# Last-step schedule: reordered column parts, part loads split across two queues, and regrouped row sums

A Trainium2 kernel in raw Bass, reviewed for correctness before it was run.

## The reference

~~~python
import numpy as np
import jax
import jax.numpy as jnp
def _softmax(x, axis=-1):
    return jax.nn.softmax(x, axis=axis)
def _gelu(x):
    return jax.nn.gelu(x, approximate=True)
def _silu(x):
    return jax.nn.silu(x)
def _sigmoid(x):
    return jax.nn.sigmoid(x)
def _layernorm(x, axis=-1, eps=1e-05):
    m = jnp.mean(x, axis=axis, keepdims=True)
    v = jnp.var(x, axis=axis, keepdims=True)
    return (x - m) / jnp.sqrt(v + eps)
def _scatter_add(tgt, idx, src, axis=0):
    return tgt.at[idx].add(src)
def _segment_sum(src, seg, n):
    return jax.ops.segment_sum(src, seg, n)
kernel_name = 'mk_rec_standalone_d1_rec_r8_07ea0b'
def setup_inputs(seed: int=0):
    np.random.seed(seed)
    _w = jnp.asarray
    def _rec_inputs():
        import jax
        import jax.numpy as jnp
        _rk = jax.random.key(seed)
        r_inputs = jax.random.uniform(jax.random.fold_in(_rk, 1), (1024, 12500), jnp.float32, 0.0, 1)
        return r_inputs
    r_inputs = _rec_inputs()
    def _L0_rec_setup():
        import jax, jax.numpy as jnp
        import numpy as np
        BATCH = 256
        BUCKETS = 12500
        DIM = 64
        key = jax.random.key(seed)
        k1, k2 = jax.random.split(key)
        inputs = jax.random.uniform(k1, (BATCH, BUCKETS), dtype=jnp.float32)
        embeddings = jax.random.normal(k2, (BUCKETS, DIM), dtype=jnp.float32)
        return {'inputs': inputs, 'embeddings': embeddings}
    _L0_rec_all = _L0_rec_setup()
    _L0_rec_in = {k: v for k, v in _L0_rec_all.items() if k in ('embeddings',)}
    del _L0_rec_all
    return {'r_inputs': r_inputs, 'L0_rec_embeddings': _L0_rec_in['embeddings']}
def reference(r_inputs, L0_rec_embeddings):
    import jax
    import jax.numpy as jnp
    def _L0_rec_ref(inputs, embeddings):
        import jax, jax.numpy as jnp
        import numpy as np
        BATCH = 256
        BUCKETS = 12500
        DIM = 64
        out = jnp.matmul(inputs, embeddings)
        s = jnp.sum(inputs, axis=-1, keepdims=True)
        out = jnp.where(s > 0, out / s, jnp.zeros_like(out))
        return out
    y = _L0_rec_ref(r_inputs, L0_rec_embeddings)
    return y
_drawn_inputs = setup_inputs
def setup_inputs(seed=0):
    import zlib
    import numpy as np
    out = dict(_drawn_inputs(seed))
    spreads = {}
    factors = {}
    for name, (base, spread) in spreads.items():
        noise = np.random.default_rng([zlib.crc32(name.encode()), seed]).standard_normal(out[name].shape)
        drawn = base * np.exp(spread * noise) if base else spread * noise
        out[name] = jnp.asarray(drawn.astype(out[name].dtype))
    for name, factor in factors.items():
        out[name] = (out[name] * factor).astype(out[name].dtype)
    return out
~~~

## The kernel before

This version passed the check below.

~~~python
import concourse.bass as bass
from concourse import mybir
from contextlib import ExitStack
def rec_kernel(nc: bass.Bass, x: bass.AP, emb: bass.AP, out: bass.AP):
    fp32 = mybir.dt.float32
    bf16 = mybir.dt.bfloat16
    u32 = mybir.dt.uint32
    ALU = mybir.AluOpType
    ACT = mybir.ActivationFunctionType
    AX = mybir.AxisListType
    BATCH, BUCKETS = x.shape
    DIM = emb.shape[1]
    P = 128
    ROWS = 32
    QUARTERS = P // ROWS
    QCOLS = BUCKETS // QUARTERS
    PAIR = 2 * ROWS
    PAIRS = 7
    CHUNKS = 2 * PAIRS
    COLS = PAIRS * PAIR
    STEPS = -(-QCOLS // COLS)
    LAST = STEPS - 1
    LAST_COLS = QCOLS - LAST * COLS
    LAST_FULL = LAST_COLS // PAIR
    LAST_REST = LAST_COLS % PAIR
    TILES = 4
    GROUPS = BATCH // ROWS // TILES
    TROWS = GROUPS * ROWS
    LOOPED = 6
    PARTS = [(0, 3), (3, 5), (5, 7)]
    SLOTS = STEPS + 2
    assert LOOPED == LAST and LOOPED % 2 == 0 and QCOLS * QUARTERS == BUCKETS
    x_view = x.rearrange("(g r) (i k) -> i r g k", r=ROWS, i=QUARTERS)
    def emb_rows(i, start, pairs):
        a = i * QCOLS + start
        return emb[bass.ds(a, pairs * PAIR), :].rearrange("(q r t) d -> r q (t d)", r=ROWS, t=2)
    ctx = ExitStack()
    with ctx:
        def sb(name, shape, dt=fp32):
            return ctx.enter_context(nc.sbuf_tensor(name, shape, dt))
        def ps(name):
            return ctx.enter_context(nc.psum_tensor(name, [P, 512], fp32))
        def sem(name):
            return ctx.enter_context(nc.semaphore(name))
        x_all = sb("x_all", [P, TILES * GROUPS, COLS])
        xt = [x_all[:, GROUPS * k:GROUPS * (k + 1), :] for k in range(TILES)]
        tt = [sb(f"transposed{k}", [P, CHUNKS, TROWS]) for k in range(TILES)]
        et = [sb(f"emb{n}", [P, PAIRS, 2 * DIM]) for n in range(2)]
        e_last = sb("emb_last", [P, PAIRS, 2 * DIM])
        dump = sb("dump", [P, GROUPS, COLS], bf16)
        table_dump = sb("table_dump", [P, 1])
        partial = sb("partial_sums", [P, SLOTS, TILES * GROUPS])
        quarter_sums = sb("quarter_sums", [P, TILES * GROUPS])
        ident = sb("ident", [P, P])
        fold = sb("fold", [P, ROWS])
        zeros = sb("zeros", [P, TROWS], bf16)
        acc_sb = [sb(f"acc_sb{h}", [P, TROWS]) for h in range(2)]
        rowsum = sb("rowsum", [P, TILES * 2])
        inverse = sb("inverse", [P, TILES * 2])
        positive = sb("positive", [P, TILES * 2], u32)
        scaled = sb("scaled", [P, 4, 2, DIM])
        result = sb("result", [P, 4, 2, DIM])
        acc = [ps(f"acc{h}") for h in range(2)]
        sum_ps = [ps(f"sum_ps{h}") for h in range(2)]
        flip = [ps(f"flip{h}") for h in range(2)]
        x_landed = [[sem(f"x_landed{q}_{k}") for k in range(TILES)] for q in range(2)]
        part_landed = [[sem(f"part_landed{h}_{m}") for m in range(len(PARTS))] for h in range(2)]
        e_landed = [sem(f"e_landed{n}") for n in range(2)]
        e_last_landed = sem("e_last_landed")
        tile_transposed = sem("tile_transposed")
        tile_summed = sem("tile_summed")
        half_multiplied = [sem(f"half_multiplied{h}") for h in range(2)]
        zeros_ready = sem("zeros_ready")
        pads_ready = sem("pads_ready")
        pad_cleared = sem("pad_cleared")
        ident_zeroed = sem("ident_zeroed")
        ident_ready = sem("ident_ready")
        fold_ready = sem("fold_ready")
        quarters_ready = sem("quarters_ready")
        sums_folded = sem("sums_folded")
        scale_ready = sem("scale_ready")
        sums_copied = sem("sums_copied")
        part_summed = sem("part_summed")
        acc_copied = [sem(f"acc_copied{h}") for h in range(2)]
        flipped = sem("flipped")
        slots_zeroed = sem("slots_zeroed")
        result_zeroed = sem("result_zeroed")
        scaled_ready = sem("scaled_ready")
        result_ready = sem("result_ready")
        stored = sem("stored")
        block = ctx.enter_context(nc.Block())
        LOWER, UPPER = (1, 0), (2, 3)
        def tile_landed(eng, k, done):
            eng.wait_ge(x_landed[0][k], done)
            eng.wait_ge(x_landed[1][k], done)
        def held(eng, value):
            return value if isinstance(value, int) else eng.snap(value)
        def load_x(eng, quarters, k, start, cols=COLS):
            for i in quarters:
                eng.dma_start(xt[k][ROWS * i:ROWS * (i + 1), :, 0:cols],
                              x_view[i, :, GROUPS * k:GROUPS * (k + 1), bass.ds(start, cols)]
                              ).then_inc(x_landed[quarters is UPPER][k], 16)
        def part_cols(m):
            q0, q1 = PARTS[m]
            return q0 * PAIR, min(q1 * PAIR, LAST_COLS)
        def load_part(eng, h, m):
            c0, c1 = part_cols(m)
            g = slice(2 * GROUPS * h, 2 * GROUPS * (h + 1))
            for i in range(QUARTERS):
                eng.dma_start(x_all[ROWS * i:ROWS * (i + 1), g, c0:c1],
                              x_view[i, :, g, LAST * COLS + c0:LAST * COLS + c1]
                              ).then_inc(part_landed[h][m], 16)
        FIRST_END, MIDDLE_END = part_cols(0)[1], part_cols(1)[1]
        ACT_SUMS = [(0, 1, 0, LAST, 0, MIDDLE_END),
                    (0, 2, 1, LAST, 0, LAST_COLS),
                    (1, 0, 2, LAST, 0, FIRST_END),
                    (1, 1, 3, LAST, 0, MIDDLE_END),
                    (1, 1, 2, LAST + 1, FIRST_END, MIDDLE_END)]
        DVE_SUMS = [[(0, LAST + 1)],
                    [(2, LAST + 2), (3, LAST + 1)]]
        def load_e(eng, n, start):
            for i in reversed(range(QUARTERS)):
                eng.dma_start(et[n][ROWS * i:ROWS * (i + 1), :, :],
                              emb_rows(i, start, PAIRS)).then_inc(e_landed[n], 16)
        def load_e_last(eng):
            eng.wait_ge(pads_ready, 1)
            for i in range(QUARTERS):
                p = ROWS * i
                start = LAST * COLS
                eng.dma_start(e_last[p:p + ROWS, 0:LAST_FULL, :],
                              emb_rows(i, start, LAST_FULL)).then_inc(e_last_landed, 16)
                row = i * QCOLS + start + LAST_FULL * PAIR
                both = LAST_REST // 2
                eng.dma_start(e_last[p:p + both, LAST_FULL, :],
                              emb[row:row + 2 * both, :].rearrange("(r t) d -> r (t d)", t=2)
                              ).then_inc(e_last_landed, 16)
                if LAST_REST % 2:
                    eng.dma_start(e_last[p + both:p + both + 1, LAST_FULL, 0:DIM],
                                  emb[row + 2 * both:row + 2 * both + 1, :]).then_inc(e_last_landed, 16)
        def slot_free(eng, done):
            eng.wait_ge(tile_transposed, done)
            eng.wait_ge(tile_summed, done)
        def load_last_step(eng, parts):
            for h in range(2):
                slot_free(eng, 4 * (LAST - 1) + 2 * h + 2)
                for m in parts:
                    load_part(eng, h, m)
        E_LAST = 16 * QUARTERS * (2 + LAST_REST % 2)
        @block.sync
        def _(sp):
            load_x(sp, LOWER, 0, 0)
            load_e(sp, 0, 0)
            for k in range(1, TILES):
                load_x(sp, LOWER, k, 0)
            load_e_last(sp)
            def next_step(s, n):
                start = held(sp, (s + 1) * COLS)
                e_free = held(sp, s + 1)
                for k in range(TILES):
                    slot_free(sp, held(sp, 4 * s + k + 1))
                    load_x(sp, LOWER, k, start)
                    if k == 1:
                        sp.wait_ge(half_multiplied[1], e_free)
                        load_e(sp, 1 - n, start)
            with sp.Fori(0, LOOPED // 2 - 1, 1) as two:
                for n in range(2):
                    next_step(two * 2 + n, n)
            next_step(LAST - 2, 0)
            load_last_step(sp, (0, 1))
            out_view = out.rearrange("(h a u p) d -> p h u a d", h=2, a=2, u=2)
            for h in range(2):
                sp.wait_ge(result_ready, h + 1)
                for u in range(2):
                    sp.dma_start(out_view[:, h, u, :, :], result[:, 2 * h + u, :, :]).then_inc(stored, 16)
            sp.wait_ge(stored, 64)
        @block.scalar
        def _(act):
            def sum_columns(k, slot, c0, c1):
                for n in range(GROUPS):
                    last = nc.scalar.activation(dump[:, n, 0:c1 - c0], xt[k][:, n, c0:c1], ACT.Copy,
                                                accum_out=partial[:, bass.ds(slot, 1), GROUPS * k + n])
                last.then_inc(tile_summed, 1)
            act.wait_ge(zeros_ready, 1)
            nc.scalar.activation(table_dump[:], zeros[:, 0:1], ACT.Copy)
            with act.Fori(0, LOOPED, 1) as s:
                landed = held(act, 32 * (s + 1))
                for k in range(TILES):
                    done = held(act, 4 * s + k + 1)
                    tile_landed(act, k, landed)
                    sum_columns(k, s, 0, COLS)
                    act.wait_ge(tile_summed, done)
            act.wait_ge(slots_zeroed, 1)
            for n, (h, m, k, slot, c0, c1) in enumerate(ACT_SUMS):
                act.wait_ge(part_landed[h][m], 64)
                sum_columns(k, slot, c0, c1)
                act.wait_ge(tile_summed, 4 * LAST + 1 + n)
            act.wait_ge(half_multiplied[1], STEPS + 1)
            nc.scalar.copy(acc_sb[1][:], acc[1][:, 0:TROWS]).then_inc(acc_copied[1], 1)
        @block.gpsimd
        def _(pool):
            nc.gpsimd.memset(e_last[:, LAST_FULL, :], 0.0).then_inc(pads_ready, 1)
            for k in range(TILES):
                load_x(pool, UPPER, k, 0)
            nc.gpsimd.memset(zeros[:], 0.0).then_inc(zeros_ready, 1)
            nc.gpsimd.memset(partial[:, STEPS:, :], 0.0).then_inc(slots_zeroed, 1)
            nc.gpsimd.memset(result[:], 0.0).then_inc(result_zeroed, 1)
            nc.gpsimd.memset(ident[:], 0.0).then_inc(ident_zeroed, 1)
            pool.wait_ge(ident_zeroed, 1)
            nc.gpsimd.affine_select(out=ident[:], in_=ident[:], compare_op=ALU.not_equal, fill=1.0, base=0,
                                    pattern=[[-1, P]], channel_multiplier=1).then_inc(ident_ready, 1)
            with pool.Fori(0, LOOPED - 1, 1) as s:
                start = held(pool, (s + 1) * COLS)
                for k in range(TILES):
                    slot_free(pool, held(pool, 4 * s + k + 1))
                    load_x(pool, UPPER, k, start)
            load_last_step(pool, (2,))
        @block.vector
        def _(dve):
            def transpose_tile(k):
                nc.vector.transpose(
                    tt[k][:].rearrange("p j (n c) -> p n j c", c=ROWS),
                    xt[k].rearrange("p n (q r t) -> p (n q) t r", t=2, r=ROWS)).then_inc(tile_transposed, 1)
            def clear_pad(k):
                nc.vector.memset(xt[k][:, :, LAST_COLS:COLS], 0.0).then_inc(pad_cleared, 1)
            dve.wait_ge(ident_ready, 1)
            nc.vector.tensor_reduce(fold[:], ident[:].rearrange("p (i r) -> p r i", r=ROWS),
                                    AX.X, ALU.add).then_inc(fold_ready, 1)
            with dve.Fori(0, LOOPED, 1) as s:
                landed = held(dve, 32 * (s + 1))
                free = held(dve, s + 1)
                for k in range(TILES):
                    tile_landed(dve, k, landed)
                    if k % 2 == 0:
                        dve.wait_ge(half_multiplied[k // 2], free)
                    transpose_tile(k)
            def transpose_part(h, m):
                q0, q1 = PARTS[m]
                dve.wait_ge(part_landed[h][m], 64)
                if m == 0:
                    for k in (2 * h, 2 * h + 1):
                        nc.vector.memset(xt[k][:, :, LAST_COLS:COLS], 0.0).then_inc(pad_cleared, 1)
                    dve.wait_ge(half_multiplied[h], STEPS)
                    dve.wait_ge(pad_cleared, 2 * h + 2)
                for k in (2 * h, 2 * h + 1):
                    for t in range(2):
                        last = nc.vector.transpose(
                            tt[k][:, 2 * q0 + t:2 * q1:2, :].rearrange("p q (n c) -> p n q c", c=ROWS),
                            xt[k][:, :, q0 * PAIR:q1 * PAIR].rearrange("p n (q r t) -> p t n q r",
                                                                       t=2, r=ROWS)[:, t])
                    last.then_inc(tile_transposed, 1)
            def sum_last_part(h):
                c0, c1 = part_cols(2)
                for k, slot in DVE_SUMS[h]:
                    nc.vector.tensor_reduce(partial[:, slot, GROUPS * k:GROUPS * (k + 1)], xt[k][:, :, c0:c1],
                                            AX.X, ALU.add).then_inc(part_summed, 1)
            def sum_steps(h):
                g = slice(16 * h, 16 * h + 16)
                nc.vector.tensor_reduce(quarter_sums[:, g], partial[:, :, g].rearrange("p s g -> p g s"),
                                        AX.X, ALU.add).then_inc(quarters_ready, 1)
            def per_block(t, h):
                v = t[:, 4 * h:4 * h + 4].rearrange("p (a u) -> p u a", a=2)
                return v.unsqueeze(3).broadcast_to((P, 2, 2, DIM))
            def scales(h):
                b = slice(4 * h, 4 * h + 4)
                dve.wait_ge(sums_folded, h + 1)
                nc.vector.tensor_copy(rowsum[:, b], sum_ps[h][:, b]).then_inc(sums_copied, 1)
                dve.wait_ge(sums_copied, h + 1)
                nc.vector.tensor_scalar(positive[:, b], rowsum[:, b], 0.0, None, ALU.is_gt).then_inc(scale_ready, 1)
                nc.vector.reciprocal(inverse[:, b], rowsum[:, b]).then_inc(scale_ready, 1)
            def finish(h):
                blocks = slice(2 * h, 2 * h + 2)
                dve.wait_ge(scale_ready, 2 * h + 2)
                dve.wait_ge(flipped, h + 1)
                nc.vector.tensor_tensor(
                    scaled[:, blocks, :, :],
                    flip[h][:, 0:2 * P].rearrange("p (u a d) -> p u a d", u=2, a=2),
                    per_block(inverse, h), ALU.mult).then_inc(scaled_ready, 1)
                dve.wait_ge(scaled_ready, h + 1)
                if h == 0:
                    dve.wait_ge(result_zeroed, 1)
                nc.vector.copy_predicated(result[:, blocks, :, :], per_block(positive, h),
                                          scaled[:, blocks, :, :]).then_inc(result_ready, 1)
            for m in range(len(PARTS)):
                transpose_part(0, m)
            dve.wait_ge(slots_zeroed, 1)
            sum_last_part(0)
            transpose_part(1, 0)
            dve.wait_ge(half_multiplied[0], STEPS + 1)
            nc.vector.tensor_copy(acc_sb[0][:], acc[0][:, 0:TROWS]).then_inc(acc_copied[0], 1)
            transpose_part(1, 1)
            transpose_part(1, 2)
            dve.wait_ge(tile_summed, 4 * LAST + 2)
            dve.wait_ge(part_summed, 1)
            sum_steps(0)
            sum_last_part(1)
            dve.wait_ge(tile_summed, 4 * LAST + len(ACT_SUMS))
            dve.wait_ge(part_summed, 3)
            sum_steps(1)
            scales(0)
            finish(0)
            scales(1)
            finish(1)
        @block.tensor
        def _(pe):
            def multiply(h, e, chunks=range(CHUNKS), final=False):
                for j in chunks:
                    for a in range(2):
                        mm = nc.tensor.matmul(acc[h][64 * a:64 * a + 64, 0:TROWS],
                                              e[:, j // 2, DIM * (j % 2):DIM * (j % 2 + 1)],
                                              tt[2 * h + a][:, j, :],
                                              start=False, stop=final and j == CHUNKS - 1)
                return mm
            pe.wait_ge(zeros_ready, 1)
            for h in range(2):
                for a in range(2):
                    mm = nc.tensor.matmul(acc[h][64 * a:64 * a + 64, 0:TROWS], zeros[:, 0:DIM], zeros[:],
                                          start=True, stop=False)
                mm.then_inc(half_multiplied[h], 1)
            with pe.Fori(0, LOOPED // 2, 1) as two:
                for n in range(2):
                    pe.wait_ge(e_landed[n], 64 * two + 64)
                    for h in range(2):
                        pe.wait_ge(tile_transposed, 8 * two + (4 * n + 2 * h + 2))
                        multiply(h, et[n]).then_inc(half_multiplied[h], 1)
            def fold_sums(h):
                pe.wait_ge(quarters_ready, h + 1)
                by_part = quarter_sums[:].rearrange("p (b w) -> p w b", w=4)
                for w in range(4):
                    mm = nc.tensor.matmul(sum_ps[h][ROWS * w:ROWS * (w + 1), 4 * h:4 * h + 4], fold[:],
                                          by_part[:, w, 4 * h:4 * h + 4], start=True, stop=True)
                mm.then_inc(sums_folded, 1)
            def flip_half(h):
                pe.wait_ge(acc_copied[h], 1)
                for u in range(2):
                    mm = nc.tensor.transpose(flip[h][:, P * u:P * (u + 1)],
                                             acc_sb[h][:, P * u:P * (u + 1)], ident[:])
                mm.then_inc(flipped, 1)
            pe.wait_ge(e_last_landed, E_LAST)
            pe.wait_ge(fold_ready, 1)
            for h in range(2):
                for m, (q0, q1) in enumerate(PARTS):
                    pe.wait_ge(tile_transposed, 4 * LAST + 6 * h + 2 * (m + 1))
                    last = multiply(h, e_last, range(2 * q0, 2 * q1), final=m == len(PARTS) - 1)
                    if (h, m) == (1, 0):
                        flip_half(0)
                last.then_inc(half_multiplied[h], 1)
            fold_sums(0)
            fold_sums(1)
            flip_half(1)
_INS = ["r_inputs", "L0_rec_embeddings"]
_OUTS = [((1024, 64), "float32")]
def kernel(**inputs):
    import numpy as _np
    import concourse.bacc as _bacc
    from concourse import mybir as _mybir
    from concourse.bass_utils import run_bass_kernel_spmd as _run
    nc = _bacc.Bacc("TRN2", target_bir_lowering=False, num_devices=1)
    arrays, args = {}, []
    for name in _INS:
        a = _np.ascontiguousarray(inputs[name])
        arrays[f"in_{name}_dram"] = a
        args.append(nc.dram_tensor(f"in_{name}_dram", a.shape, _mybir.dt.from_np(a.dtype), kind="ExternalInput").ap())
    for i, (shape, dtype) in enumerate(_OUTS):
        dt = _mybir.dt.from_np(_np.dtype(dtype))
        args.append(nc.dram_tensor(f"out_{i}_dram", shape, dt, kind="ExternalOutput").ap())
    rec_kernel(nc, *args)
    r = _run(nc, [arrays], core_ids=[0])
    got = tuple(r.results[0][f"out_{i}_dram"] for i in range(len(_OUTS)))
    return got[0]
~~~

## The change

The last step of the bucket loop is loaded in three column parts. The change loads the ragged part with the padding first, and has the sync and pool queues each load two quarters of every part, as in the earlier steps. Each queue gets its own landing semaphores, so a reader waits for 32 on both. The scalar engine's row sums are regrouped to follow the new order of arrival, and the vector engine sums the last part into one common slot.

~~~diff
--- before.py
+++ after.py
@@ -26,9 +26,9 @@
     TILES = 4
     GROUPS = BATCH // ROWS // TILES
     TROWS = GROUPS * ROWS
     LOOPED = 6
-    PARTS = [(0, 3), (3, 5), (5, 7)]
+    PARTS = [(4, 7), (0, 2), (2, 4)]
     SLOTS = STEPS + 2
     assert LOOPED == LAST and LOOPED % 2 == 0 and QCOLS * QUARTERS == BUCKETS
     x_view = x.rearrange("(g r) (i k) -> i r g k", r=ROWS, i=QUARTERS)
     def emb_rows(i, start, pairs):
@@ -63,9 +63,10 @@
         acc = [ps(f"acc{h}") for h in range(2)]
         sum_ps = [ps(f"sum_ps{h}") for h in range(2)]
         flip = [ps(f"flip{h}") for h in range(2)]
         x_landed = [[sem(f"x_landed{q}_{k}") for k in range(TILES)] for q in range(2)]
-        part_landed = [[sem(f"part_landed{h}_{m}") for m in range(len(PARTS))] for h in range(2)]
+        part_landed = [[[sem(f"part_landed{q}_{h}_{m}") for m in range(len(PARTS))] for h in range(2)]
+                       for q in range(2)]
         e_landed = [sem(f"e_landed{n}") for n in range(2)]
         e_last_landed = sem("e_last_landed")
         tile_transposed = sem("tile_transposed")
         tile_summed = sem("tile_summed")
@@ -92,8 +93,11 @@
         LOWER, UPPER = (1, 0), (2, 3)
         def tile_landed(eng, k, done):
             eng.wait_ge(x_landed[0][k], done)
             eng.wait_ge(x_landed[1][k], done)
+        def part_in(eng, h, m):
+            eng.wait_ge(part_landed[0][h][m], 32)
+            eng.wait_ge(part_landed[1][h][m], 32)
         def held(eng, value):
             return value if isinstance(value, int) else eng.snap(value)
         def load_x(eng, quarters, k, start, cols=COLS):
             for i in quarters:
@@ -102,23 +106,24 @@
                               ).then_inc(x_landed[quarters is UPPER][k], 16)
         def part_cols(m):
             q0, q1 = PARTS[m]
             return q0 * PAIR, min(q1 * PAIR, LAST_COLS)
-        def load_part(eng, h, m):
+        def load_part(eng, quarters, h, m):
             c0, c1 = part_cols(m)
             g = slice(2 * GROUPS * h, 2 * GROUPS * (h + 1))
-            for i in range(QUARTERS):
+            for i in quarters:
                 eng.dma_start(x_all[ROWS * i:ROWS * (i + 1), g, c0:c1],
                               x_view[i, :, g, LAST * COLS + c0:LAST * COLS + c1]
-                              ).then_inc(part_landed[h][m], 16)
-        FIRST_END, MIDDLE_END = part_cols(0)[1], part_cols(1)[1]
-        ACT_SUMS = [(0, 1, 0, LAST, 0, MIDDLE_END),
-                    (0, 2, 1, LAST, 0, LAST_COLS),
-                    (1, 0, 2, LAST, 0, FIRST_END),
-                    (1, 1, 3, LAST, 0, MIDDLE_END),
-                    (1, 1, 2, LAST + 1, FIRST_END, MIDDLE_END)]
-        DVE_SUMS = [[(0, LAST + 1)],
-                    [(2, LAST + 2), (3, LAST + 1)]]
+                              ).then_inc(part_landed[quarters is UPPER][h][m], 16)
+        ROW = (0, LAST_COLS)
+        ACT_SUMS = [(0, 0, 0, LAST, part_cols(0)),
+                    (0, 1, 0, LAST + 1, part_cols(1)),
+                    (0, 2, 1, LAST, ROW),
+                    (1, 0, 2, LAST, part_cols(0)),
+                    (1, 0, 3, LAST, part_cols(0)),
+                    (1, 1, 2, LAST + 1, part_cols(1)),
+                    (1, 1, 3, LAST + 1, part_cols(1))]
+        DVE_SUMS = [[0], [2, 3]]
         def load_e(eng, n, start):
             for i in reversed(range(QUARTERS)):
                 eng.dma_start(et[n][ROWS * i:ROWS * (i + 1), :, :],
                               emb_rows(i, start, PAIRS)).then_inc(e_landed[n], 16)
@@ -139,13 +144,13 @@
                                   emb[row + 2 * both:row + 2 * both + 1, :]).then_inc(e_last_landed, 16)
         def slot_free(eng, done):
             eng.wait_ge(tile_transposed, done)
             eng.wait_ge(tile_summed, done)
-        def load_last_step(eng, parts):
+        def load_last_step(eng, quarters):
             for h in range(2):
                 slot_free(eng, 4 * (LAST - 1) + 2 * h + 2)
-                for m in parts:
-                    load_part(eng, h, m)
+                for m in range(len(PARTS)):
+                    load_part(eng, quarters, h, m)
         E_LAST = 16 * QUARTERS * (2 + LAST_REST % 2)
         @block.sync
         def _(sp):
             load_x(sp, LOWER, 0, 0)
@@ -165,9 +170,9 @@
             with sp.Fori(0, LOOPED // 2 - 1, 1) as two:
                 for n in range(2):
                     next_step(two * 2 + n, n)
             next_step(LAST - 2, 0)
-            load_last_step(sp, (0, 1))
+            load_last_step(sp, LOWER)
             out_view = out.rearrange("(h a u p) d -> p h u a d", h=2, a=2, u=2)
             for h in range(2):
                 sp.wait_ge(result_ready, h + 1)
                 for u in range(2):
@@ -189,10 +194,10 @@
                     tile_landed(act, k, landed)
                     sum_columns(k, s, 0, COLS)
                     act.wait_ge(tile_summed, done)
             act.wait_ge(slots_zeroed, 1)
-            for n, (h, m, k, slot, c0, c1) in enumerate(ACT_SUMS):
-                act.wait_ge(part_landed[h][m], 64)
+            for n, (h, m, k, slot, (c0, c1)) in enumerate(ACT_SUMS):
+                part_in(act, h, m)
                 sum_columns(k, slot, c0, c1)
                 act.wait_ge(tile_summed, 4 * LAST + 1 + n)
             act.wait_ge(half_multiplied[1], STEPS + 1)
             nc.scalar.copy(acc_sb[1][:], acc[1][:, 0:TROWS]).then_inc(acc_copied[1], 1)
@@ -212,9 +217,9 @@
                 start = held(pool, (s + 1) * COLS)
                 for k in range(TILES):
                     slot_free(pool, held(pool, 4 * s + k + 1))
                     load_x(pool, UPPER, k, start)
-            load_last_step(pool, (2,))
+            load_last_step(pool, UPPER)
         @block.vector
         def _(dve):
             def transpose_tile(k):
                 nc.vector.transpose(
@@ -234,9 +239,9 @@
                         dve.wait_ge(half_multiplied[k // 2], free)
                     transpose_tile(k)
             def transpose_part(h, m):
                 q0, q1 = PARTS[m]
-                dve.wait_ge(part_landed[h][m], 64)
+                part_in(dve, h, m)
                 if m == 0:
                     for k in (2 * h, 2 * h + 1):
                         nc.vector.memset(xt[k][:, :, LAST_COLS:COLS], 0.0).then_inc(pad_cleared, 1)
                     dve.wait_ge(half_multiplied[h], STEPS)
@@ -249,10 +254,10 @@
                                                                        t=2, r=ROWS)[:, t])
                     last.then_inc(tile_transposed, 1)
             def sum_last_part(h):
                 c0, c1 = part_cols(2)
-                for k, slot in DVE_SUMS[h]:
-                    nc.vector.tensor_reduce(partial[:, slot, GROUPS * k:GROUPS * (k + 1)], xt[k][:, :, c0:c1],
+                for k in DVE_SUMS[h]:
+                    nc.vector.tensor_reduce(partial[:, LAST + 2, GROUPS * k:GROUPS * (k + 1)], xt[k][:, :, c0:c1],
                                             AX.X, ALU.add).then_inc(part_summed, 1)
             def sum_steps(h):
                 g = slice(16 * h, 16 * h + 16)
                 nc.vector.tensor_reduce(quarter_sums[:, g], partial[:, :, g].rearrange("p s g -> p g s"),
@@ -307,9 +312,9 @@
                     for a in range(2):
                         mm = nc.tensor.matmul(acc[h][64 * a:64 * a + 64, 0:TROWS],
                                               e[:, j // 2, DIM * (j % 2):DIM * (j % 2 + 1)],
                                               tt[2 * h + a][:, j, :],
-                                              start=False, stop=final and j == CHUNKS - 1)
+                                              start=False, stop=final and j == chunks[-1])
                 return mm
             pe.wait_ge(zeros_ready, 1)
             for h in range(2):
                 for a in range(2):
~~~

## The check

The check is the build for the chip, then a run in the instruction-level simulator with its race detector on. The run must end, and the outputs must be finite and agree with the reference within bounds. The ways it can end:

A. it passes
B. a data race: two accesses to the same memory (SBUF, PSUM or DRAM) that nothing orders, a PSUM bank conflict among them
C. a semaphore race: a wait that different increments can meet, or an increment or clear that is not ordered with a wait and can change what the wait sees
D. deadlock or hang: instructions wait on each other for ever, whether the build finds the cycle, the simulator stops, or the run times out
E. NaN or inf turns up in an output or on the way
F. wrong values: finite, but they differ from the reference by more than the check allows
G. a read of memory that was never written or still holds another tile's data, or an access out of bounds
H. the build refuses the kernel: no space, an operand or instruction that the hardware rules do not allow, or a check of the builder such as low-precision accumulation
I. the chip stops the program with an error

## The review, before the run

The numbers: QCOLS is 3125, COLS 448, STEPS 7, LAST 6, LAST_COLS 437, GROUPS 8, SLOTS 9. With the new PARTS, `part_cols` gives 256..437, 0..128 and 128..256.

**Part loads.** Each queue issues two DMAs per (h, m), so each new semaphore reaches 32. `part_in` waits for 32 on both, and no semaphore is fed by two queues. `slot_free` uses 22 for h=0 and 24 for h=1, which covers the step-5 transposes and sums of the tiles being overwritten. Safe.

**Padding.** Part 0 now holds columns 437..447. `transpose_part(h, 0)` waits for the part, clears the padding, then waits `pad_cleared` at 2h+2 before transposing 256..448. ACT's step-5 reads of those columns precede the memset through `tile_summed`, the DMA and `part_landed`. The new ACT sums stop at 437. Safe.

**Transposes and matmuls.** Each part adds 2 to `tile_transposed`. PE waits 26, 28, 30 and then 32, 34, 36, which match DVE's order. The chunk ranges 8..13, 0..3 and 4..7 cover all 14 chunks. `j == chunks[-1]` puts the stop on chunk 7, the last one issued. `half_multiplied` reaches 8 per half, and `flip_half(0)` waits on a copy that needs only the finished first half. No cycle.

**Coverage of the sums.** Tiles 0, 2 and 3 use slots 6, 7 and 8 for the three parts. Tile 1 uses slot 6 for the whole row. The pool memset `partial[:, STEPS:, :]` zeroes slots 7 and 8, and both writers wait for `slots_zeroed`. The ROW entry comes after ACT has waited for parts 0, 1 and 2 of half 0. The arithmetic is complete.

**Sums against their consumer.** This place deserves the least trust. The regrouping raises the half-0 entries of `ACT_SUMS` from two to three: `(0, 0, 0, LAST, part_cols(0))`, `(0, 1, 0, LAST + 1, part_cols(1))` and `(0, 2, 1, LAST, ROW)`. The loop leaves `tile_summed` at 24, so these entries raise it to 25, 26 and 27.

DVE still executes `dve.wait_ge(tile_summed, 4 * LAST + 2)`, which is 26, before `sum_steps(0)`. That was right for two entries. Now it is met once both tile 0 sums are done, while tile 1's sum may still be running.

`sum_steps(0)` reads `partial[:, :, g]` for groups 0..15 over all nine slots. That includes `partial[:, 6, 8:16]`, the accumulator outputs of the third entry.

No other path orders the two:
- `part_summed` is DVE's own.
- The half-1 part DMAs wait only for `tile_summed` 24.
- `half_multiplied[0]` depends on transposes and embeddings, not on ACT sums.
- The wait for `4 * LAST + len(ACT_SUMS)`, now 31, comes after `sum_steps(0)`.

In time the read probably comes late. DVE must first take in the three half-1 parts, roughly 4 MB of DMA, while ACT needs eight activations of 437 columns. The values would then likely be correct, but luck with timing is no ordering, and a happens-before detector should report it. If DVE did arrive early, slot 6 of tile 1 has no memset and would be read before it was ever written, so G is a smaller possibility.

**Other reads.** The half-1 sums are covered by 31 and by `part_summed` 3. `sum_last_part(1)` writes groups 16..31, apart from what `sum_steps(0)` reads. `dump` is reused only after each `tile_summed` wait.

**Build.** Six more semaphores leave the total near 46. Shapes, strides and dtypes are of the kinds already accepted.

Chances: A 8%, B 83%, C 2%, D 1%, E 2%, F 1%, G 2%, H 1%, I 0%.

Forecast: B

## The result

The version failed with a data race.

~~~text
RaceCondition: Single-core race (core 0)
READ(partial_sums) without proper synchronization with prior op WRITE(partial_sums) which is Activation instruction #210, but this READ is only synchronized with Activation instructions through #209.
Prior Instruction I-586 : ACT Activation wait:S[part_landed1_0_2]>=32 out=[dt.bfloat16@dump_set:[[3584, 128], [1, 437]], dt.float32@partial_sums_set+200:[[288, 128], [32, 1]]] in=[dt.float32@x_all_set+3584:[[14336, 128], [1, 437]], 0, 1, 0] func=ActivationFunctionType.Copy 
Current Instruction I-824 : DVE TensorReduce wait:S[part_summed]>=1 out=[dt.float32@quarter_sums_set:[[32, 128], [1, 16]]] in=[dt.float32@partial_sums_set:[[288, 128], [1, 16], [32, 9]]] op=AluOpType.add axis=AxisListType.X  update:S[quarters_ready]++1
~~~

## The repair

A later version passed the same check. Against the failing version:

~~~diff
--- before.py
+++ after.py
@@ -122,6 +122,7 @@
                     (1, 0, 3, LAST, part_cols(0)),
                     (1, 1, 2, LAST + 1, part_cols(1)),
                     (1, 1, 3, LAST + 1, part_cols(1))]
+        FIRST_HALF_SUMS = 3
         DVE_SUMS = [[0], [2, 3]]
         def load_e(eng, n, start):
             for i in reversed(range(QUARTERS)):
@@ -294,7 +295,7 @@
             nc.vector.tensor_copy(acc_sb[0][:], acc[0][:, 0:TROWS]).then_inc(acc_copied[0], 1)
             transpose_part(1, 1)
             transpose_part(1, 2)
-            dve.wait_ge(tile_summed, 4 * LAST + 2)
+            dve.wait_ge(tile_summed, 4 * LAST + FIRST_HALF_SUMS)
             dve.wait_ge(part_summed, 1)
             sum_steps(0)
             sum_last_part(1)
~~~

## Which parts matter

Each of these was run through the same check:

- only the part of the repair at lines 125 to 125 (from `DVE_SUMS = [[0], [2, 3]]`) of the failing version: failed with a data race, as before

## Why

The fault lies in two places that must agree. The change gives the first half of the batch three entries in `ACT_SUMS`, where it had two: `(0, 0, 0, LAST, part_cols(0))`, `(0, 1, 0, LAST + 1, part_cols(1))` and `(0, 2, 1, LAST, ROW)`. The vector engine's wait before `sum_steps(0)` still reads `dve.wait_ge(tile_summed, 4 * LAST + 2)`.

LAST is 6, and the looped steps raise `tile_summed` to 24. Each call of `sum_columns` adds one, on its last activation. The three first-half entries therefore raise it to 25, 26 and 27. A wait for 26 is met when the second entry is done, and the third may still be running or not yet started.

The third entry sums tile 1 into slot 6, which is `partial[:, 6, 8:16]`. `sum_steps(0)` reads `partial[:, :, g]` with groups 0 to 15 over all nine slots, so it reads those eight columns.

The tool message agrees with this:
- A slot has 32 entries, so `partial_sums_set+200` is 6 × 32 + 8: slot 6, group 8, the first output of tile 1. The input offset 3584 is 8 × 448, which is also group 8.
- The read `[[288, 128], [1, 16], [32, 9]]` is 16 groups by nine slots.
- Counting activations in the order in which they execute, there is 1 for `table_dump`, then 6 × 4 × 8 = 192 in the loop, then eight for each entry. The first two entries end at 1 + 192 + 16 = 209, and the third starts at 210. The message says that the read is synchronized through #209 and that the unordered write is #210.

The printed wait on the read, `S[part_summed]>=1`, does not help. That semaphore is raised only by the vector engine's own sums. No other path orders the pair either: the loads of the second half wait for `tile_summed` at 24, and the wait for `4 * LAST + len(ACT_SUMS)`, which is 31, comes after `sum_steps(0)`.

The repair has two parts. `FIRST_HALF_SUMS = 3` names the count, and the wait becomes `4 * LAST + FIRST_HALF_SUMS`, which is 27. Only the scalar engine raises `tile_summed`, so 27 can be reached only through the last activation of the third entry. The read then comes after every first-half activation. This is a cure: it adds the missing edge from the producer to the reader.

The run with the constant alone failed as before, because nothing used the constant. The changed wait is the line that removes the race. The constant only feeds it, and a literal 3 there would give the same value (not run).

The new `PARTS` order, the split loads, the per-queue semaphores and the choice of stop chunk are the same in the version that passed, so none of them needed repair.

The evidence does not settle whether the failing version would have given wrong values. The report shows a missing ordering. It calls the write the prior operation, but it gives no times and no output values.

## On a chip

The hazard is real on a chip: the Trainium skill's architecture overview says that the engines run in parallel, synchronize only through semaphores, and that unsynced access to the same memory is a real hazard. If the vector engine arrived early, it would add whatever lay in slot 6 of tile 1, which no memset covers, and the row sums of that tile could be wrong. Nothing shown tells how often that would happen. By the code the vector engine first transposes all the second-half parts, which gives the scalar engine time but orders nothing.

## The review in hindsight

The review was right and named the exact pair of accesses. The deciding step was to recount the first-half entries against the unchanged wait: the loop "leaves `tile_summed` at 24, so these entries raise it to 25, 26 and 27", while the wait is 26. It then found the bytes at risk, `partial[:, 6, 8:16]`, which the tool's offset 200 confirms.

It also closed the other routes by which the two accesses might have been ordered: `part_summed`, the part loads, `half_multiplied[0]` and the later wait for 31. Finally, it kept likely timing apart from ordering. It judged that the read would probably come late and still forecast a race rather than a pass or wrong values. No real flaw shows in the steps that led to the forecast.

## What to carry to other kernels

When a change adds, removes or splits entries in a list of work that raises a counting semaphore, recount every wait on that semaphore, above all those that stop part-way through the list. Here the wait written with `len(ACT_SUMS)` followed the change by itself, and the one with a literal 2 did not. For each such wait, name the last write that it covers and compare it with everything that the reader's access pattern touches. A read that timing alone makes late is still unordered, and the race detector reported this one.
